# A change to a kernel

A Trainium2 kernel in raw Bass. Each change is traced through the code before it is run; then its result is given, and at the end why.

## The inputs

The reference program's inputs, by name, type and shape:

~~~text
L0_attn_a_x: float32 [16, 512, 128]
L0_attn_a_Wqk: float32 [128, 256]
L0_attn_a_bqk: float32 [256]
L0_attn_a_Wv: float32 [128, 128]
L0_attn_a_bv: float32 [128]
L0_attn_a_Wn: float32 [128, 16]
L0_attn_a_bn: float32 [16]
L0_attn_a_Wo: float32 [128, 128]
L0_attn_a_bo: float32 [128]
L0_attn_b_wq: float32 [128, 128]
L0_attn_b_bq: float32 [128]
L0_attn_b_wk: float32 [128, 128]
L0_attn_b_bk: float32 [128]
L0_attn_b_wv: float32 [128, 128]
L0_attn_b_bv: float32 [128]
L0_attn_b_wo: float32 [128, 128]
L0_attn_b_bo: float32 [128]
L0_ffn_router_w: float32 [128, 16]
L0_ffn_gate_w: float32 [16, 128, 128]
L0_ffn_up_w: float32 [16, 128, 128]
L0_ffn_down_w: float32 [16, 128, 128]
~~~

## The kernel

This version passes the check below. Parts that the changes do not touch are left out, as marked.

~~~python
from contextlib import ExitStack
import concourse.bass as bass
from concourse import mybir
F32 = mybir.dt.float32
BF16 = mybir.dt.bfloat16
I32 = mybir.dt.int32
U32 = mybir.dt.uint32
ALU = mybir.AluOpType
ACT = mybir.ActivationFunctionType
AX = mybir.AxisListType
P = 128
D = 128
H = 16
DH = D // H
GH = 4
NG = H // GH
E = 16
K = 2
B = 16
SEQ = 512
TB = SEQ // P
T = B * SEQ
NT = T // P
# ... lines 24 to 31 left out
FIRST = (0, HALFB, 0, HALFB)
LAST = (HALFB, B, HALFB, B)
END = (HALFB, B, B + HALFB, 2 * B)
UNITS = -(-(HALFB * SEQ * K // UR + E - 1) // (GU * NX)) * GU * NX
GRP = UNITS // GU
# ... lines 37 to 39 left out
MID = B // 2
# ... lines 41 to 46 left out
LOWEST = -3.0e38
SLOTU = 8
EPS = 1e-5
SCALE = float(DH) ** -0.5
CALLS = B + 3
LNMAX = -(-K * CAP // UR)
NF = 3
def build(nc, w, out):
    ctx = ExitStack()
    with ctx:
# ... lines 57 to 68 left out
        xs = sb("xs", [P, NT, D])
# ... lines 70 to 75 left out
        rt_w = sb("rt_w", [P, E])
        a_wq = sb("a_wq", [P, D])
        a_wk = sb("a_wk", [P, D])
        a_wkv = sb("a_wkv", [P, 2 * D])
        a_wn = sb("a_wn", [P, E])
        a_wnr = sb("a_wnr", [P, D])
        a_wo = sb("a_wo", [P, D])
# ... lines 83 to 86 left out
        cols = sb("cols", [P, 7])
        a_kvb = sb("a_kvb", [P, 2 * D])
        a_bo = sb("a_bo", [P, D])
        b_bo = sb("b_bo", [P, D])
        ident = sb("ident", [P, P])
# ... lines 92 to 94 left out
        before = sb("before", [P, P], BF16)
        causal = sb("causal", [P, P])
        block8 = sb("block8", [P, P])
        headpos = sb("headpos", [P, H, DH])
        headof = sb("headof", [P, H])
        inturn = sb("inturn", [P, GH])
# ... lines 101 to 111 left out
        mv = sb("mv", [P, 2 * TB, 2])
        rstd = sb("rstd", [P, 2 * TB])
        nmr = sb("nmr", [P, 2 * TB])
        lnv = sb("lnv", [P, 2 * TB])
        mhalf = sb("mhalf", [P, 2 * TB])
        negm = sb("negm", [P, 2 * TB])
# ... lines 118 to 120 left out
        xfT = sb("xfT", [P, SEQ])
# ... lines 122 to 194 left out
        VSTEP = D + DH
        stm = [sb(f"stm{c}", [P, D]) for c in range(TB - 1)]
        ctxT = sb("ctxT", [P, SEQ])
        smax = [sb(f"smax{h}", [P, TB, H]) for h in range(2)]
        mT = sb("mT", [H, SEQ])
        m8 = sb("m8", [H, SLOTU])
        m8i = sb("m8i", [H, SLOTU], U32)
        m8f = sb("m8f", [H, SLOTU])
        idg = sb("idg", [H, H, SLOTU])
# ... lines 204 to 207 left out
        asum = sb("asum", [P, 1])
        ainv = sb("ainv", [P, 1])
        cxm = sb("cxm", [P, P])
# ... lines 211 to 217 stand in the diff
                 "w_ready sent0 sent1 counts_done tb table_done tables zeroed stored_all "
                 "xe_in0 xe_in1 xe_tp xeT_ready unit_w_ready gu_done silu_done hid_done y_done y_ready xe_in2 xe_in3 y_out0 y_out1 "
                 "slg_ready got0 got1 got_end comb_head combined_head comb0 combined "
# ... lines 221 to 224 left out
        s = {n: sem(n) for n in names.split()}
        block = ctx.enter_context(nc.Block())
        def tiles_of(b):
            return bass.ds(b * TB, TB)
        x_b = w["x"].rearrange("b (t p) d -> b p t d", p=P)
# ... lines 230 to 262 left out
        def ffn_call(b):
            return CALLS + 2 + min(b + 2, B - 2) + b
# ... lines 265 to 276 left out
            return nc.values_load_multi_w_load_instructions(
                table[seg % 2][0:1, at:at + count * GU], engines=[eng], min_val=0, max_val=E - 1)[1]
        @block.sync
# ... lines 280 to 298 stand in the diff
            for h in range(2):
                x_ahead(0, h)
            for dst, src in ((f_w[:, :, 0:D], w["f_gate"].rearrange("e d h -> d e h")),
# ... lines 302 to 305 left out
                             (cols[:, 3:4], w["b_bq"].rearrange("(p a) -> p a", a=1)),
                             (cols[:, 4:5], w["b_bk"].rearrange("(p a) -> p a", a=1)),
                             (cols[:, 6:7], w["b_bv"].rearrange("(p a) -> p a", a=1)),
                             (b_bo[:, :], w["b_bo"].rearrange("(a n) -> a n", a=1).to_broadcast([P, D]))):
                sp.dma_start(dst, src).then_inc(s["w_in2"], 16)
            with sp.Fori(1, B // 2 - 1) as i:
                for h in range(2):
                    x_ahead(i, h)
            sp.wait_ge(s["consts1"], 1)
            for area in disp:
                sp.dma_start(area[DUMMY:DUMMY + UR, :].rearrange("(p a) d -> p (a d)", a=UT), zeros[:, :]).then_inc(s["zeroed"], 16)
            for y in ybuf:
                sp.dma_start(y[ZROW:ZROW + P, :], zeros[:, 0:D]).then_inc(s["zeroed"], 16)
            for e in range(E):
                sp.wait_ge(s["sc_done"], e // 2 * UA + e % 2 * (UA // 2) + 1)
                sp.dma_start(dispB[e * SPAN:(e + 1) * SPAN, :].rearrange("(p a x) d -> p a (x d)", p=P, x=UT),
                             zeros[:, :].unsqueeze(1).to_broadcast([P, SPAN // UR, UT * D])).then_inc(s["zeroed"], 16)
            def load(seg, g):
                r = g % NX
                if g >= NX:
                    sp.wait_ge(s["xe_tp"], seg * GRP + g - NX + 1)
# ... lines 327 to 331 left out
            def ready(seg):
                if seg % 2 == 0:
                    sp.wait_ge(s["zeroed"], 16 * (4 + E + E * (seg // 2)))
                    clear_tails(sp, seg, range(E))
                sp.wait_ge(s["tables"], 2 * (seg + 1))
                sp.wait_ge(s["zeroed"], 16 * (4 + E + E * (seg // 2 + 1)))
                for h in range(2):
                    sp.wait_ge(s[f"sent{h}"], 16 * TB * K * END[seg] // 2)
                if seg < 2:
                    sp.wait_ge(s["sc_done"], UA * (B - 1 + seg))
                else:
                    sp.wait_ge(s["bsc_done"], 2 * PAIRS * (B - 1 + seg % 2))
# ... lines 344 to 347 left out
            def experts(seg):
                def store(g):
                    sp.wait_ge(s["y_ready"], g + 2 + seg * GRP)
# ... lines 351 to 375 left out
            for i in range(B - 1):
                sp.wait_ge(s["combined"], i + 1 + B)
                sp.dma_start(out_b[i], xs[:, tiles_of(i), :]).then_inc(s["x_out"], 16)
            sp.wait_ge(s["combined_head"], 1)
            sp.dma_start(out_b[B - 1][:, 0:TB - 1, :], xs[:, NT - TB:NT - 1, :]).then_inc(s["x_out"], 16)
            sp.wait_ge(s["combined"], 2 * B)
            sp.dma_start(out_b[B - 1][:, TB - 1:TB, :], xs[:, NT - 1:NT, :]).then_inc(s["x_out"], 16)
# ... lines 383 to 389 stand in the diff
            pool.memset(block8[:, :], 1.0)
            pool.memset(causal[:, :], 1.0)
            pool.memset(before[:, :], 1.0)
            pool.memset(headrow[:, :, :], 0.0)
            pool.memset(headpos[:, :, :], 0.0)
# ... lines 395 to 407 stand in the diff
                               pattern=[[1, P]], channel_multiplier=-1)
            pool.affine_select(out=headrow[:, :, :], in_=headrow[:, :, :], compare_op=ALU.not_equal, fill=1.0, base=0,
                               pattern=[[-1, H], [0, SLOTU]], channel_multiplier=1)
            pool.affine_select(out=headpos[:, :, :], in_=headpos[:, :, :], compare_op=ALU.not_equal, fill=1.0, base=0,
                               pattern=[[-DH, H], [-1, DH]], channel_multiplier=1)
            bv = block8[:, :].rearrange("p (h d) -> p h d", d=DH)
            pool.affine_select(out=bv, in_=bv, compare_op=ALU.is_ge, fill=0.0, base=0,
                               pattern=[[-DH, H], [0, DH]], channel_multiplier=1).then_inc(s["ms1"], 1)
            pool.wait_ge(s["ms1"], 1)
            pool.affine_select(out=bv, in_=bv, compare_op=ALU.is_ge, fill=0.0, base=DH - 1,
                               pattern=[[DH, H], [0, DH]], channel_multiplier=-1)
            def iota(t, base, pattern, cm):
                return pool.iota(t, base=base, pattern=pattern, channel_multiplier=cm,
# ... lines 421 to 426 left out
            iota(ebase[:, :], CAP, [[SPAN, E]], 0).then_inc(s["consts2"], 1)
# ... lines 428 to 439 left out
            def places(b, g, h):
                cols = slice(b * TB * K, (b + 1) * TB * K)
# ... lines 442 to 451 left out
                pool.tensor_tensor(soff[:, :, :], rank[:, :, :], ksign[:, :, :], ALU.mult).then_inc(s["soff_done"], 1)
                pool.wait_ge(s["sbase_done"], g + 1)
                pool.wait_ge(s["soff_done"], g + 1)
                pool.tensor_tensor(sgo[:, :, :], sbase[:, :, :], soff[:, :, :], ALU.add).then_inc(s["sgo_done"], 1)
                pool.tensor_tensor(wts[:, cols].rearrange("p (t k) -> p t k", k=K), topw[:, :, :], keep[:, :, :], ALU.mult)
                pool.wait_ge(s["sgo_done"], g + 1)
                pool.tensor_tensor(sval[:, :, :], sgo[:, :, :], keep[:, :, :], ALU.mult).then_inc(s["sval_done"], 1)
                pool.tensor_copy(expt[:, cols].rearrange("p (t k) -> p t k", k=K), topf[:, :, :])
                pool.wait_ge(s["sval_done"], g + 1)
                pool.tensor_scalar(sli[h][:, :].rearrange("p (t k) -> p t k", k=K), sval[:, :, :], float(UNSENT), None,
# ... lines 462 to 480 stand in the diff
                    settle(pool)
                for j in rows:
                    pool.indirect_dma_start(
                        out=yg[h][:, j, :], out_offset=None, in_=ybuf[second(g)],
                        in_offset=bass.IndirectOffsetOnAxis(ap=slg[h][:, j:j + 1], axis=0),
                    ).then_inc(s["got_end" if j in end else f"got{h}"], 16)
            def add_bias(b, g, row):
# ... lines 488 to 494 stand in the diff
                    pool.wait_ge(s["tables"], 2 * (seg + 1))
                    pool.wait_ge(s["w_in2"], 16 * 11)
                if at >= NX:
# ... lines 498 to 502 left out
            def masked_v(b, h, c, first=False):
                pool.wait_ge(s["tok_ready"], 2 * b + 2)
                if not first:
                    pool.wait_ge(s["pv_done"], (b - 1) * UA + GH * (c + 1))
                dst = vm[:, c, :].rearrange("p (j x) -> p j x", x=VSTEP)[:, :, 0:D].rearrange(
                    "p j (g y) -> p j g y", y=GH * DH)[:, :, :, 0:DH]
                src = toks[h][:, c, D:2 * D].rearrange("p (g j d) -> p j g d", g=NG, j=GH)
                pool.tensor_copy(dst, src).then_inc(s["vm_ready"], 1)
            def attention_a(b, u, h, last=True, next=True, fetch=True, before=True):
# ... lines 512 to 519 left out
                add_bias(b, b, a_bo)
# ... lines 521 to 523 left out
                if b >= 4:
                    pool.wait_ge(s["x1_ready"], b)
                send_rest(3, 12)
# ... lines 527 to 537 stand in the diff
                    pool.wait_ge(s["xe_tp"], group + n)
                    send(g, i, h, (j,))
            send(B - 4, B // 2 - 2, 0, (1, 2, 3))
            norm_scale(B + 2, TB)
# ... lines 542 to 561 left out
            def normed(b, n, dst, kind, q, call):
                pool.wait_ge(s["rstd_ready"], call + 1)
# ... lines 564 to 566 left out
                pool.tensor_tensor(dst[:, :, :], xs[:, tiles_of(b), :], rstd[:, at].unsqueeze(2).to_broadcast([P, TB, D]),
                                   ALU.mult).then_inc(s[kind + "_scaled"], 1)
                pool.wait_ge(s[kind + "_scaled"], n - B + 1)
                pool.tensor_tensor(dst[:, :, :], dst[:, :, :], nmr[:, at].unsqueeze(2).to_broadcast([P, TB, D]),
                                   ALU.add).then_inc(s[kind + "_xn_ready"], 1)
# ... lines 572 to 627 left out
            norm_scale(ffn_call(B - 1), TB)
            normed(B - 1, 2 * B - 1, xnf[(2 * B - 1) % NF], "ffn", 0, ffn_call(B - 1))
# ... lines 630 to 637 left out
            for b in range(2, B):
                if b == HALFB:
                    stored(3)
# ... lines 641 to 651 stand in the diff
            def apply_norm(b, n, dst, kind, q, call):
                act.wait_ge(s["rstd_ready"], call + 1)
                if kind == "ffn" and n >= NF:
                    act.wait_ge(s[f"sent{(n - NF) % 2}"], 16 * TB * K * ((n - NF) // 2 + 1))
                for j in range(TB):
                    at = q * TB + j
                    last = act.activation(dst[:, j, :], xs[:, b * TB + j, :], ACT.Identity, bias=nmr[:, at:at + 1],
                                          scale=rstd[:, at:at + 1])
                last.then_inc(s[kind + "_xn_ready"], 1)
# ... lines 661 to 667 stand in the diff
            def keys_turns(b, h):
                act.wait_ge(s["k_done"], b + 1)
                act.activation(kTs[h][:, 0:SEQ], bank[3][:, :], ACT.Identity, bias=cols[:, 1:2]).then_inc(s["kT_ready"], 1)
                act.wait_ge(s["qT_ready"], b + 1)
                for j in range(GH):
                    last = act.activation(apart[h][:, j, :], qTs[h][:, :], ACT.Copy, scale=inturn[:, j:j + 1])
                last.then_inc(s["turns_ready"], 1)
            def context_a(b):
                act.wait_ge(s["pv_done"], b * UA + UA)
                act.activation(ctxT[:, :], bank[1][:, :], ACT.Copy).then_inc(s["ctxT_ready"], 1)
            def first_weights():
                act.wait_ge(s["tables"], 2)
                act.wait_ge(s["w_in2"], 16 * 11)
# ... lines 681 to 686 left out
            def attention_a(b, u, h, last=True, next=True, fetch=True, before=True):
                if last:
                    context_a(b - 1)
                if before:
                    turned(b - 2, "ffn", xfT)
                if next:
                    turned(b + 1, "att", xnT, bank[3])
                    log_scale(b + 1)
                if before:
                    route_exp(b - 2)
                if next:
                    keys_turns(b + 1, 1 - h)
                if last and next:
                    apply_norm(b - 1, b - 1, xnf[(b - 1) % NF], "ffn", 0, b + 2)
                if not next:
                    first_weights()
# ... lines 703 to 710 stand in the diff
            context_a(B - 1)
            def experts(seg, pieces=None):
                base, G = seg * GRP, GRP
                def xT(g):
                    act.wait_ge(s["xe_tp"], g + 1 + base)
                    act.activation(xeT[g % 2][:, :, :].rearrange("p j d -> p (j d)"), bank[2][:, :],
                                   ACT.Copy).then_inc(s["xeT_ready"], 1)
                def silu(g):
                    act.wait_ge(s["gu_done"], g + 1 + base)
                    act.activation(sg[g % 2][:, :, :].rearrange("p j n -> p (j n)"), bank[3 + 2 * (g % 2)][:, :],
                                   ACT.Silu).then_inc(s["silu_done"], 1)
                def copies(g, ex):
                    act.wait_ge(s["y_done"], base + g - NX + 1)
                    for u in range(GU):
                        last = act.activation(unit_w[g % NX][:, u, :], f_w[:, bass.ds(ex[u], 1), :].rearrange("p a n -> p (a n)"),
                                              ACT.Copy)
# ... lines 727 to 749 left out
            act.wait_ge(s["w_in2"], 16 * 11)
            experts(0, chain_a)
            def masked_q(n, k, turns=range(GH)):
                if 0 in turns:
                    act.wait_ge(s["bproj_done"], 2 * n + 1)
                for j in turns:
                    last = act.activation(apart[k][:, j, :], bank[0][:, :], ACT.Identity, bias=qbias[:, j:j + 1],
                                          scale=inturn[:, j:j + 1])
                if GH - 1 in turns:
                    last.then_inc(s["qm_ready"], 1)
            def keys(n, k):
                act.wait_ge(s["bproj_done"], 2 * n + 2)
                act.activation(kTs[k][:, 0:SEQ], bank[0][:, :], ACT.Identity, bias=cols[:, 4:5]).then_inc(s["bkT_ready"], 1)
# ... lines 763 to 766 left out
            def largest(b):
                act.wait_ge(s["mT_done"], b + 1)
                act.activation(mT[:, :], bank[0][0:H, :], ACT.Copy, scale=SCALE).then_inc(s["mTs_done"], 1)
            def turned_exp(b):
                act.wait_ge(s["aeT_done"], b + 1)
                act.activation(aexpT[:, :], bank[1][:, :], ACT.Copy).then_inc(s["aeT_ready"], 1)
            def selected_x(b):
                act.wait_ge(s["xsel_done"], b + 1)
                act.activation(xsel[:, :], bank[1][:, 0:P], ACT.Copy).then_inc(s["xselq_ready"], 1)
            def context_x(b):
                act.wait_ge(s["xctx_done"], b + 1)
                act.activation(xctx[:, :], bank[1][:, 0:P], ACT.Copy).then_inc(s["xctx_ready"], 1)
# ... lines 779 to 782 left out
            def body(b, u, h, x, last=True, next=True, fetch=True, before=True):
                for n in range(PAIRS):
                    first_half_above(b, n)
                    if last and n == 5:
# ... lines 787 to 804 stand in the diff
                        route_exp(b - 2 + B)
            def start_b(g):
                if g == 2:
                    act.wait_ge(s["qbias_done"], 1)
                    act.wait_ge(s["vout_done"], 1)
                    act.activation(voutb[:, :], bank[1][:, 0:D], ACT.Copy).then_inc(s["voutb_done"], 1)
                if g == 12:
                    turned(B, "att", xnT)
                if g == 13:
                    masked_q(0, 0, range(2))
                if g == 14:
                    masked_q(0, 0, range(2, GH))
                if g == 15:
                    keys(0, 0)
            experts(1, start_b)
            each_four(act, body)
            def pieces(g):
# ... lines 822 to 825 left out
                if g == 4:
                    turned(2 * B - 2, "ffn", xfT)
# ... lines 828 to 834 left out
                if g == 13:
                    turned(2 * B - 1, "ffn", xfT)
                if g == 14:
                    route_exp(2 * B - 1)
            experts(2, pieces)
            experts(3)
        @block.vector
# ... lines 842 to 854 stand in the diff
                return last
            def row_stats(call, batches):
                if call:
                    dve.wait_ge(s["moments"], call)
                for q, b in enumerate(batches):
                    last = batch_stats(q, b)
                last.then_inc(s["stats"], 1)
            def row_aggregates(call, W):
                dve.wait_ge(s["stats"], call + 1)
                if call:
                    dve.wait_ge(s["rstd_ready"], call)
                for j in range(W):
                    last = dve.bn_aggr(mv[:, j, :], st[:, j, :])
                last.then_inc(s["moments"], 1)
            def norm(call, *batches):
                row_stats(call, batches)
                row_aggregates(call, len(batches) * TB)
            def route_max(g, at):
                lg = at[:, 0:TB * E].rearrange("p (t e) -> p t e", e=E)
                dve.wait_ge(s["logits_done"], g + 1)
                dve.tensor_reduce(lmax[:, :], lg, AX.X, ALU.max).then_inc(s["lmax_done"], 1)
# ... lines 876 to 878 left out
            def route_best(g):
# ... lines 880 to 883 left out
                dve.tensor_reduce(lsum[:, :], lexp[:, :, :], AX.X, ALU.add).then_inc(s["lsum_done"], 1)
# ... lines 885 to 904 left out
            def route_counts(g):
                dve.wait_ge(s["oneh_done"], g + 1)
                dve.tensor_reduce(ohnew[:, :], oneh[:, :, :, :].rearrange("p t k e -> p (k e) t"), AX.X,
                                  ALU.add).then_inc(s["ohnew_done"], 1)
                dve.scalar_tensor_tensor(out=sbase[:, :, :], in0=topf[:, :, :], scalar=float(SPAN), in1=kbase[:, :, :],
                                         op0=ALU.mult, op1=ALU.add).then_inc(s["sbase_done"], 1)
                if second(g):
                    dve.tensor_tensor(leftoh[:, :, :].rearrange("p (t k) e -> p t k e", k=K), oneh[:, :, :, :],
                                      capleft[:, :, :].unsqueeze(1).to_broadcast([P, TB, K, E]), ALU.mult).then_inc(s["lefts"], 1)
                    dve.wait_ge(s["lefts"], 2 * nth_second(g) + 1)
                    dve.tensor_reduce(left[:, :, :].rearrange("p t k -> p (t k)"), leftoh[:, :, :], AX.X,
                                      ALU.add).then_inc(s["lefts"], 1)
# ... lines 917 to 922 left out
            def route_ranks(g, at):
                dve.wait_ge(s["rank_done"], g + 1)
                dve.tensor_tensor(rkoh[:, :, :], at[:, P:2 * P].rearrange("p (t e) -> p t e", e=E),
                                  oneh[:, :, :, :].rearrange("p t k e -> p (t k) e"), ALU.mult).then_inc(s["rkoh_done"], 1)
                dve.wait_ge(s["ohnew_done"], g + 1)
# ... lines 928 to 934 stand in the diff
                dve.scalar_tensor_tensor(out=qTs[h][:, :], in0=bank[0][:, :], scalar=cols[:, 0:1], in1=einv[:, :],
                                         op0=ALU.add, op1=ALU.mult).then_inc(s["qT_ready"], 1)
            def k_and_v(b, h, half):
                dve.wait_ge(s["kv_done"], 2 * b + half + 1)
                dve.tensor_tensor(toks[h][:, 2 * half:2 * half + 2, :], bank[3][:, :].rearrange("p (t n) -> p t n", t=2),
                                  a_kvb[:, :].unsqueeze(1).to_broadcast([P, 2, 2 * D]), ALU.add).then_inc(s["tok_ready"], 1)
            def masked_scores(b, n, first):
# ... lines 942 to 944 left out
                dve.tensor_tensor(pTd[n % NG][:, :, :], pair[1 + n % 2][:, :, :].rearrange("p q (j t) -> p (q j) t", j=GH),
                                  causal[:, :].unsqueeze(1).to_broadcast([P, 2 * GH, P]), ALU.mult).then_inc(s["pT_ready"], 1)
            def masked_state(b, c):
                dve.wait_ge(s["state_done"], b * (TB - 1) + c + 1)
                dve.tensor_tensor(stm[c][:, :].rearrange("p (h d) -> p h d", h=H),
                                  bank[2][:, 0:D].rearrange("p (h d) -> p h d", h=H),
                                  headof[:, :].unsqueeze(2).to_broadcast([P, H, DH]), ALU.mult).then_inc(s["stm_ready"], 1)
            def residual_a(b):
                dve.wait_ge(s["bias_added"], b + 1)
                dve.wait_ge(s["o_done"], b + 1)
                xb = xs[:, tiles_of(b), :]
                dve.tensor_tensor(xb, xb, bank[0][:, :].rearrange("p (t d) -> p t d", t=TB), ALU.add).then_inc(s["x1_ready"], 1)
                dve.wait_ge(s["x1_ready"], b + 1)
            def attention_a(b, u, h, last=True, next=True, fetch=True, before=True):
                call = b + 2
                W = TB * (int(last) + int(fetch))
# ... lines 961 to 977 left out
                if fetch:
                    dve.wait_ge(s[f"x_in{h}"], 16 * (u + 2))
                    dve.wait_ge(s["moments"], call)
                    fresh = batch_stats(int(last), b + 2)
                    if not last:
                        fresh.then_inc(s["stats"], 1)
# ... lines 984 to 986 left out
                if last:
                    residual_a(b - 1)
                    dve.wait_ge(s["moments"], call)
                    batch_stats(0, b - 1).then_inc(s["stats"], 1)
# ... lines 991 to 1056 left out
            def table_slots(seg, part=range(3)):
                rowof = rowofs[seg % 2]
                cols = slice(FIRST[seg] * TB * K, LAST[seg] * TB * K)
                n = (LAST[seg] - FIRST[seg]) * TB * K
                if 0 in part:
                    dve.wait_ge(s["w_ready"], END[seg])
                    link(dve.tensor_tensor(whose[:, 0:n, :], expt[:, cols].unsqueeze(2).to_broadcast([P, n, E]),
                                           eiota[:, :].unsqueeze(1).to_broadcast([P, n, E]), ALU.is_equal))
                if 1 in part:
                    link(dve.tensor_tensor(whose[:, 0:n, :], whose[:, 0:n, :], rowof[:, :].unsqueeze(1).to_broadcast([P, n, E]),
                                           ALU.mult))
                if 2 in part:
                    dve.tensor_scalar(kept[:, cols], sent_at[:, cols], float(DUMMY), None, ALU.is_lt)
                    link(dve.tensor_reduce(shift[:, cols], whose[:, 0:n, :], AX.X, ALU.add))
                    link(dve.scalar_tensor_tensor(out=shift[:, cols], in0=sent_at[:, cols], scalar=float(-ZROW),
                                                  in1=shift[:, cols], op0=ALU.add, op1=ALU.subtract))
                    link(dve.tensor_tensor(shift[:, cols], shift[:, cols], kept[:, cols], ALU.mult))
# ... lines 1074 to 1079 stand in the diff
            dve.wait_ge(s["x_in1"], 16)
            norm(1, 1)
            each_batch_b(dve, attention_a)
            def experts(seg, pieces=None):
                base, G = seg * GRP, GRP
                def hidden(g):
                    h = g % 2
                    dve.wait_ge(s["silu_done"], g + 1 + base)
                    dve.tensor_tensor(hid[h][:, :, :].rearrange("p j n -> p (j n)"), sg[h][:, :, :].rearrange("p j n -> p (j n)"),
                                      bank[4 + 2 * h][:, :], ALU.mult).then_inc(s["hid_done"], 1)
                def y_copy(g):
                    h = g % 2
                    dve.wait_ge(s["y_done"], g + 1 + base)
                    dve.wait_ge(s[f"y_out{h}"], AHEAD + (base + g) // 2 * 16)
# ... lines 1094 to 1119 left out
            def chain_a(g):
                b = B - 1
                if g == 0:
                    residual_a(b)
                    dve.wait_ge(s["moments"], B + 2)
                    batch_stats(0, b).then_inc(s["stats"], 1)
# ... lines 1126 to 1159 left out
                if g == 18:
                    indices(0, 0)
                    indices(1, 1)
                    dve.wait_ge(s["w_in2"], 16 * 11)
                    dve.tensor_scalar(qbias[:, :], inturn[:, :], cols[:, 3:4], None, ALU.mult).then_inc(s["qbias_done"], 1)
                    dve.tensor_scalar(vbias[:, :], block8[:, :], cols[:, 6:7], None, ALU.mult).then_inc(s["vbias_done"], 1)
# ... lines 1166 to 1181 left out
            def largest(b, h, n):
                t, j, a = n // (H // 2), n % (H // 2) // 2, n % 2
                for q in range(2):
                    dve.wait_ge(s["relu_done"], 2 * (b * PAIRS + n) + q + 1)
                    head = (2 * a + q) * GH + j
                    dve.tensor_tensor_reduce(out=rel[n % RING][:, q, :], in0=pair[n % RING][:, q, 0:HALF], in1=rel[n % RING][:, q, :],
                                             scale=1.0, scalar=LOWEST, op0=ALU.add, op1=ALU.max,
# ... lines 1189 to 1195 left out
            def top_diagonal(b):
# ... lines 1197 to 1199 left out
                dve.tensor_tensor(idg[:, :, :], headrow[:, :, :], m8f[:, :].unsqueeze(1).to_broadcast([H, H, SLOTU]),
                                  ALU.mult).then_inc(s["idg_done"], 1)
            def selections(b):
                dve.wait_ge(s["idx_done"], b + 1)
                dve.tensor_copy(idc[:, :], bank[1][:, P:P + 1]).then_inc(s["idc_done"], 1)
                dve.tensor_tensor(selT[:, :, :], bank[1][:, 0:P].unsqueeze(1).to_broadcast([P, TB, P]),
                                  tokcol[:, :].unsqueeze(2).to_broadcast([P, TB, P]), ALU.is_equal).then_inc(s["sel_done"], 1)
            def selected_q(b):
                dve.wait_ge(s["qsel_done"], b + 1)
                dve.scalar_tensor_tensor(out=qsel[:, :].rearrange("p (h u) -> p h u", h=H),
                                         in0=bank[1][:, 0:P].rearrange("p (h u) -> p h u", h=H), scalar=cols[:, 3:4],
                                         in1=headof[:, :].unsqueeze(2).to_broadcast([P, H, SLOTU]), op0=ALU.add,
                                         op1=ALU.mult).then_inc(s["qsel_ready"], 1)
            def selected_max(b):
                dve.wait_ge(s["att_done"], b + 1)
                dve.tensor_reduce(amax[:, :], bank[1][:, :], AX.X, ALU.max).then_inc(s["amax_done"], 1)
                dve.wait_ge(s["amax_done"], b + 1)
                dve.tensor_scalar(aneg[:, :], amax[:, :], -SCALE, None, ALU.mult).then_inc(s["aneg_done"], 1)
            def context(b):
# ... lines 1219 to 1221 left out
                dve.tensor_tensor(cxm[:, :], bank[1][:, 0:P], block8[:, :], ALU.mult).then_inc(s["cx_ready"], 1)
            def context_out(b):
                dve.wait_ge(s["cw_done"], b + 1)
                dve.wait_ge(s["ainv_done"], b + 1)
                dve.scalar_tensor_tensor(out=cwo[:, :], in0=bank[1][:, 0:D], scalar=ainv[:, 0:1], in1=voutb[:, :],
                                         op0=ALU.mult, op1=ALU.add).then_inc(s["cw_ready"], 1)
            def residual(b):
                dve.wait_ge(s["bias_added"], b + B + 1)
                dve.wait_ge(s["bo_done"], b + 1)
                xb = xs[:, tiles_of(b), :]
                dve.tensor_tensor(xb, xb, bank[1][:, :].rearrange("p (t d) -> p t d", t=TB), ALU.add).then_inc(s["x1_ready"], 1)
                dve.wait_ge(s["x1_ready"], b + B + 1)
            def body(b, u, h, x, last=True, next=True, fetch=True, before=True):
                for n in range(PAIRS):
                    largest(b, h, n)
                    if before and n == 0:
                        residual(b - 2)
                    if fetch and n == 1:
# ... lines 1240 to 1252 stand in the diff
                    if last and n == 7:
# ... lines 1254 to 1267 stand in the diff
                    if last and n == 18:
                        selected_max(b - 1)
                    if fetch and n in (18, 19):
# ... lines 1271 to 1273 left out
                    if fetch and n == 22:
                        dve.wait_ge(s["combined"], b + 3)
                        dve.wait_ge(s["moments"], att_call(b + 2))
                        batch_stats(0, b + 2, (0, 1))
                    if fetch and n == 23:
                        batch_stats(0, b + 2, (2, 3)).then_inc(s["stats"], 1)
                    if fetch and n == 24:
                        row_aggregates(att_call(b + 2), TB)
                    if before and n == 25:
# ... lines 1283 to 1380 left out
        def _(pe):
# ... lines 1382 to 1386 left out
            def logits(g, lg):
                pe.wait_ge(s["ffn_xT_ready"], g + 1)
                for j in range(TB):
                    last = pe.matmul(lg[:, j * E:(j + 1) * E], xfT[:, j * P:(j + 1) * P], rt_w[:, :], start=True, stop=True)
                last.then_inc(s["logits_done"], 1)
            def ranks(g, lg):
# ... lines 1393 to 1395 left out
                pe.matmul(rk.rearrange("p (t n) -> p t n", n=KE), onesb[:, :],
                          ohsum[:, :].unsqueeze(1).to_broadcast([P, TB, KE]), start=True, stop=False)
                for j in range(TB - 1):
                    pe.matmul(lg[:, P + (j + 1) * KE:2 * P].rearrange("p (t n) -> p t n", n=KE), onesb[:, :],
                              oneh[:, j, :, :].rearrange("p k e -> p (k e)").unsqueeze(1).to_broadcast([P, TB - 1 - j, KE]),
# ... lines 1401 to 1409 stand in the diff
            def project_q(b):
                pe.matmul(bank[0][:, :], a_wq[:, :], xnT[:, :], start=True, stop=True).then_inc(s["q_done"], 1)
            def project_k(b):
                pe.wait_ge(s["einv_ready"], b + 1)
                pe.matmul(bank[3][:, :], a_wk[:, :], xnT[:, :], start=True, stop=True).then_inc(s["k_done"], 1)
# ... lines 1415 to 1458 left out
            def attention_a(b, u, h, last=True, next=True, fetch=True, before=True):
# ... lines 1460 to 1502 left out
                if next:
                    project_kv(b + 1, 0)
                values(b, h, 2)
                if next:
# ... lines 1507 to 1509 left out
                pe.matmul(at[:, 0:K * E], onesb[:, :], ohsum[:, :], start=True, stop=True).then_inc(s["counts_done"], 1)
            def table_rows(seg, at):
                pe.wait_ge(s["tb"], (11, 22, 45, 62)[seg])
# ... lines 1513 to 1524 stand in the diff
                base, G = seg * GRP, GRP
                if seg == 0:
                    pe.wait_ge(s["w_in2"], 16 * 11)
                def turn_x(g):
                    r = g % NX
                    pe.wait_ge(s[f"xe_in{r}"], ((base + g) // NX + 1) * 16 * GU)
                    pe.wait_ge(s["xeT_ready"], g + base)
                    for j in range(GT):
                        last = pe.transpose(bank[2][:, j * P:(j + 1) * P], xe[seg % 2][r][:, j, :], ident[:, :])
                    last.then_inc(s["xe_tp"], 1)
                def gate_up(g):
                    h, r = g % 2, g % NX
                    pe.wait_ge(s["xeT_ready"], g + 1 + base)
# ... lines 1538 to 1546 left out
                def down(g):
                    h, r = g % 2, g % NX
                    pe.wait_ge(s["hid_done"], g + 1 + base)
                    pe.wait_ge(s["y_ready"], g + base + 1)
# ... lines 1551 to 1616 left out
            def spread_indices(b):
# ... lines 1618 to 1620 left out
                pe.matmul(bank[1][:, P:P + 1], idr, ones[0:H, 0:1], start=True, stop=True).then_inc(s["idx_done"], 1)
# ... lines 1622 to 1653 left out
                last.then_inc(s["bo_done"], 1)
            def body(b, u, h, x, last=True, next=True, fetch=True, before=True):
                pe.wait_ge(s["bkT_ready"], b + 1)
# ... lines 1657 to 1663 stand in the diff
                        if b == MID + 4:
                            pe.wait_ge(s["tables"], 6)
                        ranks(b - 3 + B, bank[0])
# ... lines 1667 to 1670 left out
                    if next and n == 7:
                        if last:
                            pe.wait_ge(s["mTs_done"], b)
                        turn(b + 1 + B, "att", xnb[(x + 1) % 4])
                    if next and n == 9:
                        project_q(b + 1)
                    if last and n == 11:
                        if before:
                            pe.wait_ge(s["x1_ready"], b + B - 1)
                        spread_indices(b - 1)
                    if last and n == 14:
                        select_x(b - 1, xnb[(x - 1) % 4])
                    if last and n == 16:
# ... lines 1684 to 1694 stand in the diff
                            pe.wait_ge(s["mTs_done"], b)
# ... lines 1696 to 1702 stand in the diff
                    if last and n == 29:
                        context_out(b - 1)
                    if b in (MID + 2, MID + 3) and n == 30:
                        pe.wait_ge(s["lsub_done"], b + B - 1)
                        if b == MID + 2:
# ... lines 1708 to 1784 left out
    for n, src in _TURNED.items():
# ... lines 1786 to 1793 left out
~~~

## The check

Each version is built for the chip and then run in the instruction-level simulator with its race detector on. The run must end, and the outputs must be finite and agree with the reference within bounds. A version can fail by a data race, a semaphore race, a deadlock, NaN or inf, wrong values, a read of memory that it has not written, or a refusal by the build. The simulator fills memory that was never written with NaN and refuses most reads of bytes that still belong to an earlier tile. The race detector takes semaphore waits and drains, with what follows from them, as order. Queue order serves between TensorE's matmuls and transposes, except in the row-tile case below; on another engine it does not order a compute instruction's write after an earlier compute instruction's read, whatever the distance. It also counts as data races, when nothing orders them, two engines on one PSUM bank and 32-partition quadrant, reads included; two matmuls from different row tiles of one tiling mode into one bank and quadrant; and two Pool instructions in which different Q7 cores both read or both write the same 16 partitions, the cores being counted from each operand's start partition. A wait on an engine's compute instruction covers its earlier compute instructions. Most reads of SBUF or PSUM bytes last written under another tensor's name are refused, padding included.

## Change 1, to the kernel above

~~~diff
--- before.py
+++ after.py
@@ -211,7 +211,7 @@
         cwo = sb("cwo", [P, D])
         pair = [ctx.enter_context(nc.psum_tensor(f"pair{i}", [P, 2, 512], F32)) for i in range(RING)]
         bank = [pb(f"bank{i}") for i in range(2)] + [pair[i // 2][:, i % 2, :] for i in range(2 * RING)]
-        names = ("w_in w_in2 vm_zero consts1 consts2 consts3 headof_done qbias_done ms0 ms1 wnr x_in0 x_in1 bias_added " + " ".join(f"{k}_{n}" for k in ("att", "ffn") for n in "xn_ready tp_done xT_ready".split()) + " stats moments rs rstd_ready "
+        names = ("w_in w_in2 w_late vm_zero consts1 consts2 consts3 headof_done qbias_done ms0 ms1 ident_zero ident_ready wnr x_in0 x_in1 bias_added " + " ".join(f"{k}_{n}" for k in ("att", "ffn") for n in "xn_ready tp_done xT_ready".split()) + " stats moments rs rstd_ready "
                  ""
                  "x1_ready logits_done lmax_done lsub_done lexp_done lsum_done linv_done top_done topi_done topf_done oneh_done "
                  "rank_done rkoh_done rk_done ohnew_done ohsum_done keep_done sbase_done soff_done sval_done sgo_done slots_ready "
@@ -280,19 +280,20 @@
         def _(sp):
             for h in range(2):
                 sp.sem_inc(s[f"y_out{h}"], AHEAD)
-            for dst, src in ((a_wq[:, :], w["a_Wqk"][:, 0:D]), (a_wk[:, :], w["a_Wqk"][:, D:2 * D]),
+            sp.dma_start(xs[:, tiles_of(0), :], x_b[0]).then_inc(s["x_in0"], 16)
+            for dst, src in ((a_wn[:, :], w["a_Wn"]), (a_wq[:, :], w["a_Wqk"][:, 0:D]), (a_wk[:, :], w["a_Wqk"][:, D:2 * D]),
                              (a_wkv[:, 0:D], w["a_Wqk"][:, D:2 * D]), (a_wkv[:, D:2 * D], w["a_Wv"]),
-                             (a_wn[:, :], w["a_Wn"]), (a_wo[:, :], w["a_Wo"]),
                              (cols[:, 0:1], w["a_bqk"][0:D].rearrange("(p a) -> p a", a=1)),
                              (cols[:, 1:2], w["a_bqk"][D:2 * D].rearrange("(p a) -> p a", a=1)),
                              (cols[:, 5:6], w["a_bnr"].rearrange("(p a) -> p a", a=1)),
                              (a_kvb[:, 0:D], w["a_bqk"][D:2 * D].rearrange("(a n) -> a n", a=1).to_broadcast([P, D])),
                              (a_kvb[:, D:2 * D], w["a_bv"].rearrange("(a n) -> a n", a=1).to_broadcast([P, D])),
-                             (a_bo[:, :], w["a_bo"].rearrange("(a n) -> a n", a=1).to_broadcast([P, D])),
-                             (rt_w[:, :], w["f_router"])):
+                             ):
                 sp.dma_start(dst, src).then_inc(s["w_in"], 16)
-            for h in range(2):
-                sp.dma_start(xs[:, tiles_of(h), :], x_b[h]).then_inc(s[f"x_in{h}"], 16)
+            sp.dma_start(xs[:, tiles_of(1), :], x_b[1]).then_inc(s["x_in1"], 16)
+            for dst, src in ((a_bo[:, :], w["a_bo"].rearrange("(a n) -> a n", a=1).to_broadcast([P, D])),
+                             (a_wo[:, :], w["a_Wo"]), (rt_w[:, :], w["f_router"])):
+                sp.dma_start(dst, src).then_inc(s["w_late"], 16)
             def x_ahead(i, h):
                 sp.wait_ge(s[f"x_in{h}"], (i + 1) * 16)
                 sp.dma_start(xs[:, tiles_of(2 * i + 2 + h), :], x_b[2 * i + 2 + h]).then_inc(s[f"x_in{h}"], 16)
@@ -383,7 +384,25 @@
             sp.wait_ge(s["x_out"], 16 * (B + 1))
         @block.gpsimd
         def _(pool):
-            pool.memset(ident[:, :], 0.0)
+            def norm_scale(call, W):
+                pool.wait_ge(s["moments"], call + 1)
+                if call < CALLS:
+                    pool.wait_ge(s["att_xn_ready"], min(call, B))
+                    pool.wait_ge(s["ffn_xn_ready"], max(call - 3, 0))
+                else:
+                    pool.wait_ge(s["ffn_xn_ready"], B)
+                pool.tensor_scalar(lnv[:, 0:W], mv[:, 0:W, 1], EPS, None, ALU.add).then_inc(s["rs"], 1)
+                pool.tensor_scalar(negm[:, 0:W], mv[:, 0:W, 0], -1.0, None, ALU.mult)
+                pool.wait_ge(s["rs"], 2 * call + 1)
+                pool.tensor_tensor(rstd[:, 0:W], lnv[:, 0:W], mhalf[:, 0:W], ALU.pow).then_inc(s["rs"], 1)
+                pool.wait_ge(s["rs"], 2 * call + 2)
+                pool.tensor_tensor(nmr[:, 0:W], negm[:, 0:W], rstd[:, 0:W], ALU.mult).then_inc(s["rstd_ready"], 1)
+            pool.memset(ident[:, :], 0.0).then_inc(s["ident_zero"], 1)
+            pool.memset(mhalf[:, :], -0.5).then_inc(s["ident_zero"], 1)
+            pool.wait_ge(s["ident_zero"], 2)
+            pool.affine_select(out=ident[:, :], in_=ident[:, :], compare_op=ALU.not_equal, fill=1.0, base=0,
+                               pattern=[[-1, P]], channel_multiplier=1).then_inc(s["ident_ready"], 1)
+            norm_scale(0, TB)
             pool.memset(ones[:, :], 1.0)
             pool.memset(onesb[:, :], 1.0)
             pool.memset(zeros[:, :], 0.0).then_inc(s["consts1"], 1)
@@ -395,13 +414,10 @@
             pool.memset(ohsum[:, :], 0.0)
             pool.memset(vmyg[:, :], 0.0).then_inc(s["vm_zero"], 1)
             pool.memset(m8f[:, :], -1.0)
-            pool.memset(mhalf[:, :], -0.5)
             for k in range(K):
                 pool.memset(ksign[:, :, k], 2.0 * k - 1.0)
                 pool.memset(kbase[:, :, k], float(CAP - 1 + k - UNSENT)).then_inc(s["ms0"], 1)
             pool.wait_ge(s["ms0"], K)
-            pool.affine_select(out=ident[:, :], in_=ident[:, :], compare_op=ALU.not_equal, fill=1.0, base=0,
-                               pattern=[[-1, P]], channel_multiplier=1)
             pool.affine_select(out=causal[:, :], in_=causal[:, :], compare_op=ALU.is_ge, fill=0.0, base=0,
                                pattern=[[1, P]], channel_multiplier=-1)
             pool.affine_select(out=before[:, :], in_=before[:, :], compare_op=ALU.is_ge, fill=0.0, base=-1,
@@ -462,19 +478,6 @@
                                    ALU.add).then_inc(s["slots_ready"], 1)
                 pool.tensor_scalar(sent_at[:, cols].rearrange("p (t k) -> p t k", k=K), sval[:, :, :], float(UNSENT), None,
                                    ALU.add).then_inc(s["w_ready"], 1)
-            def norm_scale(call, W):
-                pool.wait_ge(s["moments"], call + 1)
-                if call < CALLS:
-                    pool.wait_ge(s["att_xn_ready"], min(call, B))
-                    pool.wait_ge(s["ffn_xn_ready"], max(call - 3, 0))
-                else:
-                    pool.wait_ge(s["ffn_xn_ready"], B)
-                pool.tensor_scalar(lnv[:, 0:W], mv[:, 0:W, 1], EPS, None, ALU.add).then_inc(s["rs"], 1)
-                pool.tensor_scalar(negm[:, 0:W], mv[:, 0:W, 0], -1.0, None, ALU.mult)
-                pool.wait_ge(s["rs"], 2 * call + 1)
-                pool.tensor_tensor(rstd[:, 0:W], lnv[:, 0:W], mhalf[:, 0:W], ALU.pow).then_inc(s["rs"], 1)
-                pool.wait_ge(s["rs"], 2 * call + 2)
-                pool.tensor_tensor(nmr[:, 0:W], negm[:, 0:W], rstd[:, 0:W], ALU.mult).then_inc(s["rstd_ready"], 1)
             def fetch(g, h, rows=range(TB * K), end=()):
                 if 0 in rows:
                     pool.wait_ge(s["slg_ready"], g + 1)
@@ -488,7 +491,6 @@
                 pool.wait_ge(s["att_xn_ready"], g + 1)
                 xb = xs[:, tiles_of(b), :]
                 pool.tensor_tensor(xb, xb, row[:, :].unsqueeze(1).to_broadcast([P, TB, D]), ALU.add).then_inc(s["bias_added"], 1)
-            pool.wait_ge(s["w_in"], 16 * 13)
             def copies(seg, g):
                 at = seg * GRP + g
                 if g == 0:
@@ -527,11 +529,11 @@
                 norm_scale(b + 2, norm_width(b))
                 if b >= 3:
                     send(b - 3, (b - 3) // 2, 1 - h, (0,))
-            norm_scale(0, TB)
             pool.wait_ge(s["vm_zero"], 1)
             for c in range(TB):
                 masked_v(0, 0, c, True)
             norm_scale(1, TB)
+            pool.wait_ge(s["w_late"], 16 * 3)
             each_batch_b(pool, attention_a)
             def send_beside(g, i, h, group, tiles=range(TB)):
                 for n, j in enumerate(tiles):
@@ -641,11 +643,6 @@
                 fetch(B + b, b % 2, end=range(K * (TB - 1), K * TB) if b == B - 1 else ())
         @block.scalar
         def _(act):
-            act.wait_ge(s["w_in"], 16 * 13)
-            act.activation(a_wnr[:, :].rearrange("p (h d) -> p h d", h=H),
-                           a_wn[:, :].unsqueeze(2).to_broadcast([P, H, DH]), ACT.Copy).then_inc(s["wnr"], 1)
-            act.activation(cols[:, 2:3], cols[:, 5:6], ACT.Copy, scale=-1.0).then_inc(s["wnr"], 1)
-            act.wait_ge(s["wnr"], 2)
             def turned(n, kind, dst, src=bank[0]):
                 act.wait_ge(s[kind + "_tp_done"], n + 1)
                 act.activation(dst[:, :], src[:, :], ACT.Copy).then_inc(s[kind + "_xT_ready"], 1)
@@ -661,7 +658,6 @@
             def route_exp(g):
                 act.wait_ge(s["lsub_done"], g + 1)
                 act.activation(lexp[:, :, :], lsub[:, :, :], ACT.Exp).then_inc(s["lexp_done"], 1)
-            act.wait_ge(s["consts3"], 1)
             def log_scale(b):
                 act.wait_ge(s["n_done"], b + 1)
                 act.activation(einv[:, :], bank[3][:, :], ACT.Exp, bias=cols[:, 2:3], scale=-1.0).then_inc(s["einv_ready"], 1)
@@ -703,8 +699,14 @@
                 if fetch:
                     apply_norm(b + 2, b + 2, xna, "att", int(last), b + 2)
             apply_norm(0, 0, xna, "att", 0, 0)
+            act.wait_ge(s["w_in"], 16 * 10)
+            act.activation(a_wnr[:, :].rearrange("p (h d) -> p h d", h=H),
+                           a_wn[:, :].unsqueeze(2).to_broadcast([P, H, DH]), ACT.Copy).then_inc(s["wnr"], 1)
+            act.activation(cols[:, 2:3], cols[:, 5:6], ACT.Copy, scale=-1.0).then_inc(s["wnr"], 1)
+            act.wait_ge(s["wnr"], 2)
             turned(0, "att", xnT, bank[3])
             log_scale(0)
+            act.wait_ge(s["consts3"], 1)
             keys_turns(0, 0)
             apply_norm(1, 1, xna, "att", 0, 1)
             each_batch_b(act, attention_a)
@@ -787,18 +789,18 @@
                         largest(b - 1)
                     if next and n == 7:
                         turned(b + 1 + B, "att", xnT)
-                    if next and 10 <= n < 14:
-                        masked_q(b + 1, 1 - h, range(n - 10, n - 9))
+                    if next and n in (10, 12, 14, 15):
+                        masked_q(b + 1, 1 - h, ((10, 12, 14, 15).index(n),))
                     if last and n == 14:
                         selected_x(b - 1)
+                    if next and n == 17:
+                        keys(b + 1, 1 - h)
                     if last and n == 20:
                         selected_exp(b - 1)
-                    if next and n == 20:
-                        keys(b + 1, 1 - h)
+                    if before and n == 20:
+                        turned(b - 2 + B, "ffn", xfT)
                     if last and n == 22:
                         turned_exp(b - 1)
-                    if before and n == 23:
-                        turned(b - 2 + B, "ffn", xfT)
                     if last and n == 24:
                         context_x(b - 1)
                     if before and n == 26:
@@ -842,13 +844,6 @@
         def _(dve):
             dve.sem_inc(s["y_ready"], 1)
             dve.sem_inc(s["rk_done"], 1)
-            dve.wait_ge(s["consts2"], 1)
-            dve.tensor_reduce(headof[:, :], headpos[:, :, :], AX.X, ALU.add).then_inc(s["headof_done"], 1)
-            dve.wait_ge(s["headof_done"], 1)
-            dve.tensor_reduce(inturn[:, :], headof[:, :].rearrange("p (g j) -> p j g", j=GH), AX.X,
-                              ALU.add).then_inc(s["consts3"], 1)
-            dve.wait_ge(s["consts3"], 1)
-            dve.wait_ge(s["w_in"], 16 * 13)
             def batch_stats(q, b, tiles=range(TB)):
                 for j in tiles:
                     last = dve.bn_stats(st[:, q * TB + j, :], xs[:, b * TB + j, :])
@@ -928,7 +923,6 @@
                 dve.tensor_tensor(ohsum[:, :], ohsum[:, :], ohnew[:, :], ALU.add).then_inc(s["ohsum_done"], 1)
                 dve.wait_ge(s["rkoh_done"], g + 1)
                 dve.tensor_reduce(rank[:, :, :].rearrange("p t k -> p (t k)"), rkoh[:, :, :], AX.X, ALU.add).then_inc(s["rk_done"], 1)
-            dve.wait_ge(s["w_in"], 16 * 13)
             def scaled_q(b, h):
                 dve.wait_ge(s["einv_ready"], b + 1)
                 dve.wait_ge(s["q_done"], b + 1)
@@ -1074,6 +1068,13 @@
                     link(dve.tensor_scalar(slots[:, cols], shift[:, cols], float(ZROW), None, ALU.add))
             dve.wait_ge(s["x_in0"], 16)
             norm(0, 0)
+            dve.wait_ge(s["consts2"], 1)
+            dve.tensor_reduce(headof[:, :], headpos[:, :, :], AX.X, ALU.add).then_inc(s["headof_done"], 1)
+            dve.wait_ge(s["headof_done"], 1)
+            dve.tensor_reduce(inturn[:, :], headof[:, :].rearrange("p (g j) -> p j g", j=GH), AX.X,
+                              ALU.add).then_inc(s["consts3"], 1)
+            dve.wait_ge(s["consts3"], 1)
+            dve.wait_ge(s["w_in"], 16 * 10)
             scaled_q(0, 0)
             for half in range(2):
                 k_and_v(0, 0, half)
@@ -1240,13 +1241,13 @@
                         indices(b + 2, h)
                     if b == MID + 2 and n == 29:
                         table_counts(2, bank[0])
-                    if b == MID + 3 and n == 1:
+                    if b == MID + 3 and n == 14:
                         table_starts(2)
-                    if b == MID + 3 and n == 2:
+                    if b == MID + 3 and n == 16:
                         table_rows(2)
                     if b == MID + 3 and n == 30:
                         table_copy(2, bank[0])
-                    if b >= 3 and n == 3:
+                    if b >= 3 and n == 2:
                         route_ranks(b - 3 + B, bank[0])
                     if last and n == 6:
                         top_values(b - 1)
@@ -1254,14 +1255,14 @@
                         top_places(b - 1)
                     if last and n == 8:
                         top_diagonal(b - 1)
-                    if before and n == 9:
+                    if before and n == 4:
                         dve.wait_ge(s["moments"], ffn_call(b - 2))
                         batch_stats(0, b - 2, (0, 1))
                     if last and n == 11:
                         selections(b - 1)
-                    if before and n == 12:
+                    if before and n == 5:
                         batch_stats(0, b - 2, (2, 3)).then_inc(s["stats"], 1)
-                    if before and n == 13:
+                    if before and n == 9:
                         row_aggregates(ffn_call(b - 2), TB)
                     if last and n == 15:
                         selected_q(b - 1)
@@ -1401,9 +1402,6 @@
                               start=False, stop=False)
                 pe.matmul(rk, before[:, :], oneh[:, :, :, :].rearrange("p t k e -> p (t k e)"), start=False,
                           stop=True).then_inc(s["rank_done"], 1)
-            pe.wait_ge(s["consts3"], 1)
-            pe.wait_ge(s["wnr"], 1)
-            pe.wait_ge(s["w_in"], 16 * 13)
             def project_n(b):
                 pe.wait_ge(s["att_xT_ready"], b + 1)
                 pe.matmul(bank[3][:, :], a_wnr[:, :], xnT[:, :], start=True, stop=True).then_inc(s["n_done"], 1)
@@ -1513,12 +1511,17 @@
                 for n, src in enumerate((trow, texpc)):
                     last = pe.matmul(at[0:1, n * UNITS:(n + 1) * UNITS], src[:, 0:1], ident[:, 0:UNITS], start=True, stop=True)
                 last.then_inc(s["table_done"], 1)
+            pe.wait_ge(s["ident_ready"], 1)
             turn(0, "att", xna, bank[3])
+            pe.wait_ge(s["wnr"], 1)
+            pe.wait_ge(s["w_in"], 16 * 10)
             project_n(0)
             project_q(0)
             project_k(0)
             for half in range(2):
                 project_kv(0, half)
+            pe.wait_ge(s["consts3"], 1)
+            pe.wait_ge(s["w_late"], 16 * 3)
             each_batch_b(pe, attention_a)
             values(B - 1, 1, TB - 1)
             def experts(seg, pieces=None):
@@ -1657,7 +1660,7 @@
                 pe.wait_ge(s["kdiff_done"], b + 1)
                 for n in range(PAIRS):
                     scores(b, h, n, not last)
-                    if b >= 3 and n == 3:
+                    if b >= 3 and n == 1:
                         pe.wait_ge(s["lsub_done"], b + B - 2)
                         if b == MID + 3:
                             pe.wait_ge(s["tables"], 5)
@@ -1684,11 +1687,11 @@
                         select_q(b - 1)
                     if last and n == 18:
                         selected_scores(b - 1, 1 - h)
-                    if next and n == 20:
+                    if next and n == 17:
                         project_k(b + 1)
                     if last and n == 22:
                         turn_exp(b - 1)
-                    if before and n == 23:
+                    if before and n == 20:
                         if next:
                             pe.wait_ge(s["bkT_ready"], b + 2)
                         else:
@@ -1696,7 +1699,7 @@
                         turn(b - 2 + B, "ffn", xnf[(b - 2 + B) % NF])
                     if last and n == 24:
                         context_x(b - 1, xnb[(x - 1) % 4])
-                    if before and n == 25:
+                    if before and n == 23:
                         logits(b - 2 + B, bank[0])
                     if last and n == 26:
                         context(b - 1)
~~~

### Trace

1. Hunks in order.
   - Names: adds `w_late`, `ident_zero`, `ident_ready`.
   - SP: `x_b[0]` goes first; the `w_in` list shrinks; `x_b[1]` follows; `a_bo`, `a_wo`, `rt_w` move to `w_late`.
   - Pool: `norm_scale` is defined early; `ident` and `mhalf` are set first; `norm_scale(0, TB)` moves up; the `w_in` wait goes and a `w_late` wait enters before `each_batch_b`.
   - ACT: the `a_wnr` and `cols[:, 2:3]` block moves behind `apply_norm(0, ...)`; the `consts3` wait moves behind `log_scale(0)`.
   - ACT body: `masked_q` moves to n = 10, 12, 14, 15; `keys` 20 to 17; `turned` ffn 23 to 20.
   - DVE: the `headof`/`inturn` block and `w_in` wait move behind `norm(0, 0)`. Body: `table_starts` 1 to 14, `table_rows` 2 to 16, `route_ranks` 3 to 2, the ffn moments from 9, 12, 13 to 4, 5, 9.
   - PE: start waits move and split. Body: `ranks` 3 to 1, `project_k` 20 to 17, ffn `turn` 23 to 20, `logits` 25 to 23.

2. DMA counts. The new `w_in` list is `a_wn`, `a_wq`, `a_wk`, two halves of `a_wkv`, three columns of `cols`, two halves of `a_kvb`: 10, matching `16 * 10`. `w_late` has 3, matching `16 * 3`. Each wait asks for the full total, which the Trainium skill's DMA page requires because engines finish independently. The counts close.

3. Readers of the late weights. `a_bo` is read by Pool's `add_bias` inside `attention_a`, after its `w_late` wait. `rt_w` is read by PE's `logits`, also after PE's `w_late` wait. PE's start reads `a_wnr` after `wnr`, and `a_wq`, `a_wk`, `a_wkv` after `w_in` 160. DVE reads `cols[:, 0:1]` and `a_kvb` after 160. No printed read precedes its load.

4. Is `ident` ready for the first transpose? The two memsets bring `ident_zero` to 2, Pool waits for 2, `affine_select` increments `ident_ready`, and PE waits before `turn(0, ...)`. `mhalf` is covered by the same wait before the `pow`. All these operands are SBUF operands on Pool and start at partition 0, so the Q7 cores keep their own partitions.

5. Does the start deadlock? DVE waits `x_in0` at 16, runs `norm(0, 0)`, giving `moments` 1. Pool's `norm_scale(0, TB)` needs `moments` 1 and `att_xn_ready` 0, giving `rstd_ready` 1. ACT's `apply_norm(0)` needs 1. Pool then reaches `consts2`, which DVE now awaits after `norm(0, 0)`. PE turns, ACT builds `a_wnr`, PE runs `project_n(0)`, ACT gives `einv_ready`. `keys_turns` reads `inturn` after `consts3`. `norm_scale(1)` needs `att_xn_ready` 1, already given. No cycle. ACT reads `xs` tile 0 through the chain `x_in0`, `stats`, `moments`, `rstd_ready`, so that is ordered.

6. Body, `masked_q` and `project_q`: PE projects at n = 9 into `bank[0]`, and ACT's four turns end at n = 15 with `qm_ready`. PE at n = 17 has already issued scores through 17, so ACT can reach 15. No cycle shows here. ACT's `keys` at 17 waits `bproj_done` at `2 * n + 2`, delivered by PE's `project_k` at its own 17. This closes for the PSUM side on printed lines, apart from the wait inside the left-out second-layer `project_k`.

7. Body, the buffer that `keys` writes. The line is `act.activation(kTs[k][:, 0:SEQ], bank[0][:, :], ...)` with only `act.wait_ge(s["bproj_done"], 2 * n + 2)` in front. Called as `keys(b + 1, 1 - h)`, it overwrites `kTs[1 - h]`. Batch b uses index h, so `kTs[1 - h]` holds the keys of batch b - 1. Is every reader of those old keys finished by then? The scores of batch b - 1 belong to the previous body and are finished on PE before `project_k`. One printed use of batch b - 1 with index `1 - h` remains in this body: `if last and n == 18: selected_scores(b - 1, 1 - h)`.

8. What that call reads. Its body is left out, but the printed neighbours fix its role. DVE's `selected_q` makes `qsel` from `bank[1]`, and `selected_max` reduces `bank[1]` after `att_done`. The product of `qsel` with a batch's keys needs the keys of b - 1, and the argument `1 - h` is the index under which they lie. The other selected stages that need normalised x take `xnb[(x - 1) % 4]` instead, so the index has no other evident use.

9. Order by hand at b = 1, h = 1 (`last` and `next` both true). Old order on PE: `selected_scores(0, 0)` at n = 18, then `project_k(2)` at n = 20, then `bproj_done`, then ACT's `keys(2, 0)`. Because MATMULs complete in program order, as the Trainium skill's TensorE page states, the wait on `bproj_done` covered the read at 18. New order on PE: `project_k(2)` at n = 17 increments `bproj_done` to 2 * 2 + 2 = 6; then scores 18; then `selected_scores(0, 0)` reading `kTs[0]`. ACT's `keys(2, 0)` needs only 6 and the printed ACT steps up to n = 17, so it may write `kTs[0]` while or before the matmul at 18 reads it.

10. Could another wait order them? ACT's `first_half_above(b, 17)` concerns scores 17, issued before `project_k`. ACT's next wait tied to `selected_scores` is `selected_exp` at n = 20, which comes after `keys`. Inside `selected_scores` a wait for ACT would only order it behind the overwrite, and it would then use the wrong batch's keys. The suspicion stands.

11. Remaining places. PE's `turn` at 20 waits `bkT_ready` at b + 2, which `keys` at 17 gives; `logits` at 23 waits `ffn_xT_ready` from ACT at 20. DVE's moments at 4, 5, 9 keep their order behind `residual` at 0, which waits `x1_ready`. `ranks` at 1 waits `lsub_done`, and `route_ranks` follows at 2.

12. `table_starts(2)` at n = 14 of body MID + 3, while PE waits `tables` at 5 at n = 1. If `table_starts` gave that fifth increment, PE would hang; its increments are left out, and only `table_counts` and `table_copy` take the bank that this wait protects. That body comes much later than b = 1 anyway.

13. Forecast: the start-up reordering holds. The move of `project_k` and `keys` to 17, ahead of `selected_scores` at 18, leaves ACT's write of `kTs[1 - h]` unordered with PE's read, from the first body with both flags set. The detector should report a data race before wrong values are compared.

Verdict before the run: it fails with a data race (chance of passing: 10 in 100).

### Result

The version failed with a data race.

~~~text
RaceCondition: Single-core race (core 0)
WRITE(kT0) without proper synchronization with prior op READ(kT0) which is PE instruction #2539, but this WRITE is only synchronized with PE instructions through #2536.
Prior Instruction I-23140 :  PE Matmult wait:S[qsel_ready]>=1 out=[dt.float32@bank1_set:[[512, 128], [1, 512]]] in=[dt.float32@kT0_set:[[768, 128], [1, 512]], dt.float32@qsel_set:[[128, 128], [1, 128]]] start_tensor_calc=True stop_tensor_calc=True tile_size=(128, 128) tile_position=(0, 0)  update:S[att_done]++1
Current Instruction I-9760 : ACT Activation wait:S[bproj_done]>=6 out=[dt.float32@kT0_set:[[768, 128], [1, 512]]] in=[dt.float32@bank0_set:[[512, 128], [1, 512]], dt.float32@cols_set+4:[[7, 128], [1, 1]], 1, 0] func=ActivationFunctionType.Identity  update:S[bkT_ready]++1
~~~

## Trying a fix

Steps 7 to 10 name this fault. PE #2539 is `selected_scores(0, 0)` reading kT0; bproj_done >= 6 reaches only #2536, `project_k(2)`. The increment must follow that read, so `project_k` goes behind it at n = 18, with `keys`, needing no extra wait.

~~~diff
--- before.py
+++ after.py
@@ -794,5 +794,5 @@
                     if last and n == 14:
                         selected_x(b - 1)
-                    if next and n == 17:
+                    if next and n == 18:
                         keys(b + 1, 1 - h)
                     if last and n == 20:
@@ -1688,5 +1688,5 @@
                     if last and n == 18:
                         selected_scores(b - 1, 1 - h)
-                    if next and n == 17:
+                    if next and n == 18:
                         project_k(b + 1)
                     if last and n == 22:
~~~

At n = 18 the printed order on PE puts `selected_scores` before `project_k`, so `bproj_done` again covers the read of the old keys. `keys` still precedes the `turn` at 20, which waits for `bkT_ready`. No count changes. The remaining risk is a fault hidden so far, chiefly the fifth `tables` increment if `table_starts` gives it, or a bank wait in left-out lines; the bank arguments make the former unlikely. Chance of passing: 86 in 100.

The patched version passed the check.

The run confirms that `project_k` behind `selected_scores` removes the reported race and that no other fault shows under the check; nothing was run on a chip. It cures the fault. "The increment must follow that read" is too strong: an ACT wait for `att_done` of at least b before `keys` would also order the write. The patch gives up one position of the move, from n = 17 to 18. The `keys` hunk was not tested alone. The second-layer body of `project_k` is left out: that #2536 is its matmul is inferred from the awaited count of 6, and the passing run agrees with it.

## Why change 1 failed

The rule is in the check: a wait on an engine's compute instruction covers its earlier compute instructions, so it gives no order against a later read. In the original kernel `project_k` stood at n = 20, after the read at 18, and the same wait covered it.

A chip is exposed too: the Trainium skill's overview says engines run in parallel and unsynchronised access to one memory is a real hazard.

The trace in hindsight. The forecast was right. Steps 7 to 9 decided it. Step 8 inferred the read from printed neighbours because the body of `selected_scores` is left out; the message confirms it. Step 10's reading of `first_half_above` and `selected_exp` also rested on left-out bodies, and the race report bears it out.

Step 12 says "only `table_counts` and `table_copy` take the bank"; DVE's `route_ranks(b - 3 + B, bank[0])` takes it too. The hang it weighed is not a fault under the check: the patched version keeps `table_starts(2)` at n = 14 and the `tables` wait at 5 at n = 1, and it passed. Step 6's doubt over the left-out wait in `project_k` likewise raised no fault in that run.

To carry over. When a producer whose semaphore releases another engine's overwrite moves earlier on its queue, list the reads of the overwritten buffer that it has now passed, since its increment no longer covers them.
